# Chunk order in the norm pipeline, and batched, double-buffered building of the slot-to-token table in the routing stage

A Trainium2 kernel in raw Bass, reviewed for correctness before it was run.

## The reference

~~~python
import numpy as np
import jax
import jax.numpy as jnp
def _softmax(x, axis=-1):
    return jax.nn.softmax(x, axis=axis)
def _gelu(x):
    return jax.nn.gelu(x, approximate=True)
def _silu(x):
    return jax.nn.silu(x)
def _sigmoid(x):
    return jax.nn.sigmoid(x)
def _layernorm(x, axis=-1, eps=1e-05):
    m = jnp.mean(x, axis=axis, keepdims=True)
    v = jnp.var(x, axis=axis, keepdims=True)
    return (x - m) / jnp.sqrt(v + eps)
def _scatter_add(tgt, idx, src, axis=0):
    return tgt.at[idx].add(src)
def _segment_sum(src, seg, n):
    return jax.ops.segment_sum(src, seg, n)
kernel_name = 'mk_macaron_d1_jaxref_r8_84358b'
def setup_inputs(seed: int=0):
    np.random.seed(seed)
    _w = jnp.asarray
    def _L0_attn_setup():
        import jax, jax.numpy as jnp
        import numpy as np
        import math
        B, S, D = (2, 512, 128)
        H, HD = (16, 64)
        WIN = 128
        G = 32
        SCALE = 1.0 / math.sqrt(HD)
        def _forward(x, wq, wk, wv, wo, ws1, bs1, ws2, bs2):
            b, s, d = x.shape
            neg = jnp.finfo(x.dtype).min
            h = jax.nn.gelu(x @ ws1 + bs1, approximate=False)
            scores = (h @ ws2 + bs2).squeeze(-1)
            causal_bs = jnp.triu(jnp.ones((b, s), bool), 1)
            scores = jnp.where(causal_bs, neg, scores)
            _, idx = jax.lax.top_k(scores, min(G, s))
            g_tok = jnp.take_along_axis(x, idx[:, :, None], axis=1)
            q = (x @ wq).reshape(b, s, H, HD).transpose(0, 2, 1, 3)
            k = (x @ wk).reshape(b, s, H, HD).transpose(0, 2, 1, 3)
            v = (x @ wv).reshape(b, s, H, HD).transpose(0, 2, 1, 3)
            gk = (g_tok @ wk).reshape(b, -1, H, HD).transpose(0, 2, 1, 3)
            gv = (g_tok @ wv).reshape(b, -1, H, HD).transpose(0, 2, 1, 3)
            nw = s // WIN
            qw = q.reshape(b, H, nw, WIN, HD)
            kw = k.reshape(b, H, nw, WIN, HD)
            vw = v.reshape(b, H, nw, WIN, HD)
            att = jnp.einsum('bhwqd,bhwkd->bhwqk', qw, kw) * SCALE
            cm = jnp.triu(jnp.ones((WIN, WIN), bool), 1)
            att = jnp.where(cm, neg, att)
            p = jax.nn.softmax(att, axis=-1)
            local_out = jnp.einsum('bhwqk,bhwkd->bhwqd', p, vw).reshape(b, H, s, HD)
            gatt = jnp.einsum('bhsd,bhgd->bhsg', q, gk) * SCALE
            gp = jax.nn.softmax(gatt, axis=-1)
            global_out = jnp.einsum('bhsg,bhgd->bhsd', gp, gv)
            out = (local_out + global_out).transpose(0, 2, 1, 3).reshape(b, s, H * HD)
            return out @ wo
        key = jax.random.key(seed)
        ks = jax.random.split(key, 9)
        w = 0.02
        return {'x': jax.random.normal(ks[0], (B, S, D), jnp.float32), 'wq': jax.random.normal(ks[1], (D, H * HD), jnp.float32) * w, 'wk': jax.random.normal(ks[2], (D, H * HD), jnp.float32) * w, 'wv': jax.random.normal(ks[3], (D, H * HD), jnp.float32) * w, 'wo': jax.random.normal(ks[4], (H * HD, D), jnp.float32) * w, 'ws1': jax.random.normal(ks[5], (D, D // 4), jnp.float32) * w, 'bs1': jnp.zeros((D // 4,), jnp.float32), 'ws2': jax.random.normal(ks[6], (D // 4, 1), jnp.float32) * w, 'bs2': jnp.zeros((1,), jnp.float32)}
    _L0_attn_in = _L0_attn_setup()
    def _L0_ffn_setup():
        import jax, jax.numpy as jnp
        import numpy as np
        B, S, H = (2, 256, 128)
        E, I, K = (8, 512, 2)
        def _moe_forward(x, gate_w, wg, wu, wd):
            b, s, h = x.shape
            x_flat = x.reshape(-1, h)
            logits = x_flat @ gate_w.T
            top_v, top_i = jax.lax.top_k(logits, K)
            probs = jax.nn.softmax(top_v.astype(jnp.float32), axis=-1).astype(logits.dtype)
            one_hot = jax.nn.one_hot(top_i, E, dtype=probs.dtype)
            combine = jnp.einsum('tk,tke->et', probs, one_hot)
            def body(acc, ws):
                wge, wue, wde, we = ws
                hidden = jax.nn.silu(x_flat @ wge.T) * (x_flat @ wue.T)
                return (acc + we[:, None] * (hidden @ wde.T), None)
            out, _ = jax.lax.scan(body, jnp.zeros_like(x_flat), (wg, wu, wd, combine))
            return out.reshape(b, s, h)
        key = jax.random.key(seed)
        ks = jax.random.split(key, 5)
        scale_h = 1.0 / np.sqrt(H)
        scale_i = 1.0 / np.sqrt(I)
        x = jax.random.normal(ks[0], (B, S, H), dtype=jnp.float32)
        gate_w = jax.random.normal(ks[1], (E, H), dtype=jnp.float32) * scale_h
        wg = jax.random.normal(ks[2], (E, I, H), dtype=jnp.float32) * scale_h
        wu = jax.random.normal(ks[3], (E, I, H), dtype=jnp.float32) * scale_h
        wd = jax.random.normal(ks[4], (E, H, I), dtype=jnp.float32) * scale_i
        return {'x': x, 'gate_w': gate_w, 'wg': wg, 'wu': wu, 'wd': wd}
    _L0_ffn_in = _L0_ffn_setup()
    _d = {'L0_attn_x': _L0_attn_in['x'], 'L0_attn_wq': _L0_attn_in['wq'], 'L0_attn_wk': _L0_attn_in['wk'], 'L0_attn_wv': _L0_attn_in['wv'], 'L0_attn_wo': _L0_attn_in['wo'], 'L0_attn_ws1': _L0_attn_in['ws1'], 'L0_attn_bs1': _L0_attn_in['bs1'], 'L0_attn_ws2': _L0_attn_in['ws2'], 'L0_attn_bs2': _L0_attn_in['bs2'], 'L0_ffn_gate_w': _L0_ffn_in['gate_w'], 'L0_ffn_wg': _L0_ffn_in['wg'], 'L0_ffn_wu': _L0_ffn_in['wu'], 'L0_ffn_wd': _L0_ffn_in['wd']}
    _x0 = _d['L0_attn_x']
    _d['L0_attn_x'] = jax.random.normal(jax.random.fold_in(jax.random.key(seed), 1), (8, 512, 128), dtype=_x0.dtype)
    del _x0
    return _d
def reference(L0_attn_x, L0_attn_wq, L0_attn_wk, L0_attn_wv, L0_attn_wo, L0_attn_ws1, L0_attn_bs1, L0_attn_ws2, L0_attn_bs2, L0_ffn_gate_w, L0_ffn_wg, L0_ffn_wu, L0_ffn_wd):
    def _L0_attn_ref(x, wq, wk, wv, wo, ws1, bs1, ws2, bs2):
        import jax, jax.numpy as jnp
        import numpy as np
        import math
        B, S, D = (2, 512, 128)
        H, HD = (16, 64)
        WIN = 128
        G = 32
        SCALE = 1.0 / math.sqrt(HD)
        def _forward(x, wq, wk, wv, wo, ws1, bs1, ws2, bs2):
            b, s, d = x.shape
            neg = jnp.finfo(x.dtype).min
            h = jax.nn.gelu(x @ ws1 + bs1, approximate=False)
            scores = (h @ ws2 + bs2).squeeze(-1)
            causal_bs = jnp.triu(jnp.ones((b, s), bool), 1)
            scores = jnp.where(causal_bs, neg, scores)
            _, idx = jax.lax.top_k(scores, min(G, s))
            g_tok = jnp.take_along_axis(x, idx[:, :, None], axis=1)
            q = (x @ wq).reshape(b, s, H, HD).transpose(0, 2, 1, 3)
            k = (x @ wk).reshape(b, s, H, HD).transpose(0, 2, 1, 3)
            v = (x @ wv).reshape(b, s, H, HD).transpose(0, 2, 1, 3)
            gk = (g_tok @ wk).reshape(b, -1, H, HD).transpose(0, 2, 1, 3)
            gv = (g_tok @ wv).reshape(b, -1, H, HD).transpose(0, 2, 1, 3)
            nw = s // WIN
            qw = q.reshape(b, H, nw, WIN, HD)
            kw = k.reshape(b, H, nw, WIN, HD)
            vw = v.reshape(b, H, nw, WIN, HD)
            att = jnp.einsum('bhwqd,bhwkd->bhwqk', qw, kw) * SCALE
            cm = jnp.triu(jnp.ones((WIN, WIN), bool), 1)
            att = jnp.where(cm, neg, att)
            p = jax.nn.softmax(att, axis=-1)
            local_out = jnp.einsum('bhwqk,bhwkd->bhwqd', p, vw).reshape(b, H, s, HD)
            gatt = jnp.einsum('bhsd,bhgd->bhsg', q, gk) * SCALE
            gp = jax.nn.softmax(gatt, axis=-1)
            global_out = jnp.einsum('bhsg,bhgd->bhsd', gp, gv)
            out = (local_out + global_out).transpose(0, 2, 1, 3).reshape(b, s, H * HD)
            return out @ wo
        return _forward(x, wq, wk, wv, wo, ws1, bs1, ws2, bs2)
    def _L0_ffn_ref(x, gate_w, wg, wu, wd):
        import jax, jax.numpy as jnp
        import numpy as np
        B, S, H = (2, 256, 128)
        E, I, K = (8, 512, 2)
        def _moe_forward(x, gate_w, wg, wu, wd):
            b, s, h = x.shape
            x_flat = x.reshape(-1, h)
            logits = x_flat @ gate_w.T
            top_v, top_i = jax.lax.top_k(logits, K)
            probs = jax.nn.softmax(top_v.astype(jnp.float32), axis=-1).astype(logits.dtype)
            one_hot = jax.nn.one_hot(top_i, E, dtype=probs.dtype)
            combine = jnp.einsum('tk,tke->et', probs, one_hot)
            def body(acc, ws):
                wge, wue, wde, we = ws
                hidden = jax.nn.silu(x_flat @ wge.T) * (x_flat @ wue.T)
                return (acc + we[:, None] * (hidden @ wde.T), None)
            out, _ = jax.lax.scan(body, jnp.zeros_like(x_flat), (wg, wu, wd, combine))
            return out.reshape(b, s, h)
        return _moe_forward(x, gate_w, wg, wu, wd)
    x = L0_attn_x
    x = x + 0.5 * _L0_ffn_ref(_layernorm(x, axis=-1), L0_ffn_gate_w, L0_ffn_wg, L0_ffn_wu, L0_ffn_wd)
    x = x + _L0_attn_ref(_layernorm(x, axis=-1), L0_attn_wq, L0_attn_wk, L0_attn_wv, L0_attn_wo, L0_attn_ws1, L0_attn_bs1, L0_attn_ws2, L0_attn_bs2)
    x = x + 0.5 * _L0_ffn_ref(_layernorm(x, axis=-1), L0_ffn_gate_w, L0_ffn_wg, L0_ffn_wu, L0_ffn_wd)
    return x
_drawn_inputs = setup_inputs
def setup_inputs(seed=0):
    import zlib
    import numpy as np
    out = dict(_drawn_inputs(seed))
    spreads = {'L0_attn_bs1': (0.0, 0.8)}
    factors = {'L0_attn_wq': 6.807, 'L0_attn_wk': 7.294, 'L0_attn_ws1': 8.0, 'L0_attn_ws2': 8.0}
    for name, (base, spread) in spreads.items():
        noise = np.random.default_rng([zlib.crc32(name.encode()), seed]).standard_normal(out[name].shape)
        drawn = base * np.exp(spread * noise) if base else spread * noise
        out[name] = jnp.asarray(drawn.astype(out[name].dtype))
    for name, factor in factors.items():
        out[name] = (out[name] * factor).astype(out[name].dtype)
    return out
~~~

## The kernel before

This version passed the check below.

Parts that the change does not touch are left out, as marked.

~~~python
import numpy as np
import concourse.bass as bass
from concourse import mybir
from concourse.alu_op_type import AluOpType as ALU
from contextlib import ExitStack
F32 = mybir.dt.float32
F32R = mybir.dt.float32r
U32 = mybir.dt.uint32
ACT = mybir.ActivationFunctionType
AX = mybir.AxisListType
B, S, D = 8, 512, 128
T = B * S
P = 128
NT = T // P
CH = T // S
TPC = S // P
E, I = 8, 512
J = I // P
H, HD = 16, 64
HP = H * HD // P
WIN = 128
NW = S // WIN
G = 32
SH = D // 4
CAND = B + G
SC = 2 * WIN + 2 * G
KC = NW * (WIN + G)
SLOT_TILES = -(-2 * T // P) + E
WE = 2 * I
EPS = 1e-5
SCALE = 1.0 / HD ** 0.5
TAKEN = float(np.finfo(np.float32).min)
MASKED = float(np.nextafter(np.float32(TAKEN), np.float32(0)))
def hold(eng, buf):
    eng.sem_inc(buf["held"], 1)
START = 1
# ... lines 37 to 53 left out
class Scope:
# ... lines 55 to 68 left out
    def sb(self, name, shape, dt=F32):
        return self.stack.enter_context(self.nc.sbuf_tensor(name, shape, dt))
    def ps(self, name, shape, dt=F32):
        return self.stack.enter_context(self.nc.psum_tensor(name, shape, dt))
    def sem(self, name):
        self.own.append(self.stack.enter_context(self.nc.semaphore(name)))
        return self.own[-1]
def first_stage(nc, sems, buf, dram):
    sc = Scope(nc)
    N = 4
    buf["held"] = sems.enter_context(nc.semaphore("held"))
    with sc:
        w_t = {n: sc.sb(f"{n}_t", [HD, H, D]) for n in ("wq", "wk", "wv", "wo")}
        bank = [sc.ps(f"fold_bank{n}", [P, N, D]) for n in range(8)]
        qk_in, vo_in, loaded, made, hi_done, lo_done = (
            sc.sem(f"fold_{n}") for n in ("qk_in", "vo_in", "loaded", "made", "hi_done", "lo_done"))
        folds = [("qk", "wq", "wk", n) for n in range(0, H, N)] + [("vo", "wv", "wo", n) for n in range(0, H, N)]
        with nc.Block() as block:
            @block.sync
            def _(sp):
# ... lines 89 to 95 left out
            def _(pe):
                for i, (name, a, b, first) in enumerate(folds):
                    pe.wait_ge(qk_in if name == "qk" else vo_in, 32)
                    for n in range(N):
                        last = nc.tensor.matmul(bank[i][:, n, :], w_t[a][:, first + n, :], w_t[b][:, first + n, :],
                                                start=True, stop=True)
                    last.then_inc(made, 1)
            @block.scalar
            def _(act):
# ... lines 105 to 114 left out
def norm_stage(nc, buf, dram, tag, source, use):
    sc = Scope(nc)
    X, ident = buf["X"], buf["ident"]
    UPDATES = TPC if source == "pairs" else 1
    norm, route, attend = use != "store", use == "route", use == "attend"
    with sc:
        x_norm = [sc.sb(f"x_norm{k}{tag}", [P, TPC, D]) for k in range(2)]
        stats = [sc.sb(f"stats{k}{tag}", [P, TPC, 6]) for k in range(2)]
        mean_var = [sc.sb(f"mean_var{k}{tag}", [P, TPC, 2]) for k in range(2)]
        std = [sc.sb(f"std{k}{tag}", [P, TPC]) for k in range(2)]
        rstd = [sc.sb(f"rstd{k}{tag}", [P, TPC]) for k in range(2)]
        xnt = [sc.sb(f"xnt{k}{tag}", [P, S]) for k in range(2)]
        incoming = [sc.sb(f"incoming{k}{tag}", [P, 2 * S]) for k in range(2)]
        eps = sc.sb(f"eps{tag}", [P, 1])
        xnt_ps = [sc.ps(f"xnt_ps{k}{tag}", [P, S]) for k in range(2)]
        lg_ps = [sc.ps(f"lg_ps{k}{tag}", [P, TPC, E]) for k in range(2)]
        names = ["half_added", "x_updated", "stats_done", "aggr_done",
                 "std_done", "rstd_done", "normed", "turned", "hi_done", "lo_done", "xnt_done", "logits_done",
                 "logits_kept", "eps_set", "head_kept"]
        s = {n: sc.sem(f"{n}{tag}") for n in names}
        stored = [sc.sem(f"stored{k}{tag}") for k in range(2)]
        pairs_in = [sc.sem(f"pairs_in{k}{tag}") for k in range(2)]
        pair_of = [incoming[k][:].rearrange("p (t j d) -> p t j d", t=TPC, j=2) for k in range(2)]
        def chunks(eng, first, second, third):
            first(Step(0), 0)
            first(Step(1), 1)
            second(Step(0), 0)
            with eng.Fori(0, CH - 3, 2) as c:
                for k in range(2):
                    first(Step(c, k + 2), k)
                    second(Step(c, k + 1), 1 - k)
                    third(Step(c, k), k)
            second(Step(CH - 1), 1)
            third(Step(CH - 2), 0)
            third(Step(CH - 1), 1)
        def nothing(c, k):
            pass
        def index(c):
            return c.base + c.offset
        start(nc, [*s.values(), *stored])
        with nc.Block() as block:
            @block.sync
            def _(sp):
                row_tiles = (dram["xn"] if norm else dram["out"]).rearrange("(c t p) d -> c p t d", p=P, t=TPC)
                def store(c, k):
                    if route:
                        sp.wait_ge(s["normed"], c.count(TPC, TPC))
                        sp.dma_start(row_tiles[index(c)], x_norm[k][:]).then_inc(stored[k], 16)
                    elif not norm:
                        sp.wait_ge(s["x_updated"], c.count(UPDATES, UPDATES))
                        sp.dma_start(row_tiles[index(c)], X[:, bass.ts(index(c), TPC), :]).then_inc(stored[k], 16)
                chunks(sp, nothing, store, nothing)
                if route or not norm:
                    for k in range(2):
                        sp.wait_ge(stored[k], START + 16 * CH // 2)
            @block.gpsimd
            def _(pool):
                if source == "pairs":
                    for c in range(CH):
                        if c >= 2:
                            pool.wait_ge(s["x_updated"], START + UPDATES * (c - 1))
                        for t in range(TPC):
                            for j in range(2):
                                nc.gpsimd.indirect_dma_start(
                                    pair_of[c % 2][:, t, j, :], None, dram["y"],
                                    bass.IndirectOffsetOnAxis(ap=buf["slot"][:, c * TPC + t, j:j + 1], axis=0))\
                                    .then_inc(pairs_in[c % 2], 16)
            @block.tensor
            def _(pe):
                def turn(c, k):
# ... lines 185 to 188 left out
                    for t in range(TPC):
                        last = nc.tensor.transpose(xnt_ps[k][:, t * P:(t + 1) * P], x_norm[k][:, t, :], ident[:])
                    last.then_inc(s["turned"], 1)
                def logits(c, k):
                    if route:
                        pe.wait_ge(s["xnt_done"], c.count(1, 1))
                        c.wait(pe, s["logits_kept"], 1, -1)
                        for t in range(TPC):
                            last = nc.tensor.matmul(lg_ps[k][:, t, :], xnt[k][:, t * P:(t + 1) * P], buf["gate"][:],
                                                    start=True, stop=True)
                        last.then_inc(s["logits_done"], 1)
                chunks(pe, nothing, turn, logits)
            @block.scalar
            def _(act):
# ... lines 203 to 208 left out
                def keep(c, k):
                    if norm:
                        act.wait_ge(s["turned"], c.count(1, 1))
                    if attend:
                        nc.scalar.copy(buf["xn_hi"][:, bass.ts(index(c), S)], xnt_ps[k][:]).then_inc(s["hi_done"], 1)
                        kx_c = buf["kx"][:, bass.ts(index(c), KC)].rearrange("p (w c) -> p w c", w=NW)
                        nc.scalar.copy(kx_c[:, :, 0:WIN], xnt_ps[k][:].rearrange("p (w c) -> p w c", w=NW))\
                            .then_inc(s["hi_done"], 1)
# ... lines 217 to 219 left out
                if norm:
                    act.wait_ge(s["eps_set"], START + 1)
                chunks(act, root, keep, nothing)
            @block.vector
            def _(dve):
                def update(c, k):
                    if source == "pairs":
                        dve.wait_ge(pairs_in[k], 128 // 2 * c.base + (128 // 2 * (c.offset - k) + 128))
                        for j in range(2):
                            if j:
                                dve.wait_ge(s["half_added"], c.count(TPC, TPC))
                            for t in range(TPC):
                                at = index(c) * TPC + t
                                nc.vector.scalar_tensor_tensor(
                                    X[:, at, :], pair_of[k][:, t, j, :], buf["weight"][:, at, j:j + 1],
                                    X[:, at, :], ALU.mult, ALU.add).then_inc(s["x_updated" if j else "half_added"], 1)
                    if norm:
                        if source:
# ... lines 238 to 247 left out
                def normalise(c, k):
# ... lines 249 to 256 left out
                    if route and (not isinstance(c.base, int) or index(c) >= 2):
                        dve.wait_ge(stored[k], 8 * c.base + (8 * (c.offset - k) + START))
                    for t in range(TPC):
                        nc.vector.tensor_scalar(x_norm[k][:, t, :], X[:, index(c) * TPC + t, :],
                                                mean_var[k][:, t, 0:1], rstd[k][:, t:t + 1],
                                                ALU.subtract, ALU.mult).then_inc(s["normed"], 1)
                    if attend:
                        dve.wait_ge(s["normed"], c.count(TPC, 1))
                        nc.vector.tensor_copy(buf["xn_head"][:, index(c), :], x_norm[k][0:CAND, 0, :])\
                            .then_inc(s["head_kept"], 1)
                def keep(c, k):
                    if attend:
                        dve.wait_ge(s["hi_done"], c.count(2, 2))
                        xn = bass.ts(index(c), S)
                        nc.vector.tensor_tensor(buf["xn_lo"][:, xn], xnt_ps[k][:], buf["xn_hi"][:, xn].bitcast(F32),
                                                ALU.subtract).then_inc(s["lo_done"], 1)
                    if route:
                        dve.wait_ge(s["logits_done"], c.count(1, 1))
                        nc.vector.tensor_copy(buf["logits"][:, bass.ts(index(c), TPC), :], lg_ps[k][:])\
                            .then_inc(s["logits_kept"], 1)
                if norm:
                    nc.vector.memset(eps[:], EPS).then_inc(s["eps_set"], 1)
                chunks(dve, update, normalise, keep)
def route_stage(nc, buf, dram, tag):
    sc = Scope(nc)
    logits = buf["logits"]
    NS = SLOT_TILES
    with sc:
        stage = [sc.sb(f"w_stage{k}{tag}", [P, 3 * I]) for k in range(2)]
        top = sc.sb(f"top{tag}", [P, NT, 8])
        top_i = sc.sb(f"top_i{tag}", [P, NT, 8], U32)
        pick = sc.sb(f"pick{tag}", [P, NT, 2])
        diff = sc.sb(f"diff{tag}", [P, NT])
        e2 = sc.sb(f"e2{tag}", [P, NT])
        den = sc.sb(f"den{tag}", [P, NT])
        soft = sc.sb(f"soft{tag}", [P, NT, 2])
        oh = sc.sb(f"oh{tag}", [P, NT, 2, E])
        member = sc.sb(f"member{tag}", [P, NT, E])
        count = [sc.sb(f"count{k}{tag}", [P, NT, E]) for k in range(2)]
        before = sc.sb(f"before{tag}", [P, NT, E])
        padded = sc.sb(f"padded{tag}", [P, E])
        padded_i = sc.sb(f"padded_i{tag}", [P, E], U32)
        tiles_i = sc.sb(f"tiles_i{tag}", [P, E], U32)
        tiles = sc.sb(f"tiles{tag}", [P, E])
        end = [sc.sb(f"end{k}{tag}", [P, E]) for k in range(2)]
        base = sc.sb(f"base{tag}", [P, E])
        where = sc.sb(f"where{tag}", [P, NT, 2, E])
        slot = sc.sb(f"slot{tag}", [P, NT, 2])
        tile_i = sc.sb(f"tile_i{tag}", [P, NT, 2], U32)
        tile_f = sc.sb(f"tile_f{tag}", [P, NT, 2])
        lane = sc.sb(f"lane{tag}", [P, NT, 2])
        past = sc.sb(f"past{tag}", [1, NS, E])
        owner = sc.sb(f"owner{tag}", [1, NS])
        R = 4
        in_lane = sc.sb(f"in_lane{tag}", [P, R, P], F32R)
        in_tile = sc.sb(f"in_tile{tag}", [P, R, NS], F32R)
        rank_ps = sc.ps(f"rank_ps{tag}", [P, NT, E])
        count_ps = sc.ps(f"count_ps{tag}", [P, NT, E])
        table_ps = sc.ps(f"table_ps{tag}", [P, NS])
        w_in = [sc.sem(f"w_in{k}{tag}") for k in range(2)]
        names = ["w_hi_done", "w_lo_done", "placed", "tabled"]
        s = {n: sc.sem(f"r_{n}{tag}") for n in names}
        consts_in, chain, e2_done, member_done, counted, cleared = (
            sc.sem(f"r_{n}{tag}") for n in ("consts_in", "chain", "e2_done", "member_done", "counted", "cleared"))
        c_lower = sc.sb(f"lower{tag}", [P, P])
        c_ones = sc.sb(f"ones{tag}", [P, P])
        c_iota = sc.sb(f"iota{tag}", [P, P])
        c_token = sc.sb(f"token{tag}", [P, NT])
        c_tile = sc.sb(f"tile_iota{tag}", [1, NS, E])
        zero = sc.sb(f"zero{tag}", [P, P], F32R)
        consts = ((c_lower, "lower"), (c_ones, "ones"), (c_iota, "iota_row"), (c_token, "token"),
                  (c_tile, "iota_tile"))
        def weights(e):
            down = buf["w_down"][:, bass.ts(e, WE)].rearrange("p (j a d) -> p j a d", j=J, a=2)
            return bass.ts(e, WE), down[:, :, 0, :], down[:, :, 1, :]
        def stage_down(k):
            return stage[k][:, WE:].rearrange("p (j d) -> p j d", j=J)
        start(nc, s.values())
        with nc.Block() as block:
            @block.sync
            def _(sp):
                for k in range(2):
                    sp.dma_start(stage[k][:], dram["w_ffn"][k]).then_inc(w_in[k], 16)
                for dst, name in consts:
                    sp.dma_start(dst[:], dram[name]).then_inc(consts_in, 16)
                with sp.Fori(0, E - 3, 2) as e:
                    for k in range(2):
                        sp.wait_ge(s["w_lo_done"], Step(e, k).count(2, 2))
                        sp.dma_start(stage[k][:], dram["w_ffn"][e + (k + 2)]).then_inc(w_in[k], 16)
            @block.scalar
            def _(act):
                def split_hi(e, k):
                    act.wait_ge(w_in[k], 8 * e.base + (8 * (e.offset - k) + 16))
                    up, down_hi, _ = weights(e.base + e.offset)
                    nc.scalar.copy(buf["w_hi"][:, up], stage[k][:, 0:WE]).then_inc(s["w_hi_done"], 1)
                    nc.scalar.copy(down_hi, stage_down(k)).then_inc(s["w_hi_done"], 1)
                for e in range(2):
                    split_hi(Step(e), e)
                act.wait_ge(chain, 2 * NT + 1)
                nc.scalar.activation(e2[:], diff[:], ACT.Exp).then_inc(e2_done, 1)
                with act.Fori(2, E - 1, 2) as e:
                    for k in range(2):
                        split_hi(Step(e, k), k)
            @block.gpsimd
            def _(pool):
                with pool.Fori(0, E - 1, 2) as e:
                    for k in range(2):
                        pool.wait_ge(s["w_hi_done"], Step(e, k).count(2, 2))
                        up, down_hi, down_lo = weights(e + k)
                        nc.gpsimd.tensor_tensor(buf["w_lo"][:, up], stage[k][:, 0:WE], buf["w_hi"][:, up].bitcast(F32),
                                                ALU.subtract).then_inc(s["w_lo_done"], 1)
                        nc.gpsimd.tensor_tensor(down_lo, stage_down(k), down_hi.bitcast(F32), ALU.subtract)\
                            .then_inc(s["w_lo_done"], 1)
            @block.tensor
            def _(pe):
                pe.wait_ge(consts_in, 16 * len(consts))
                pe.wait_ge(member_done, 1)
                nc.tensor.matmul(rank_ps[:], c_lower[:], member[:], start=True, stop=True)
                nc.tensor.matmul(count_ps[:], c_ones[:], member[:], start=True, stop=True).then_inc(counted, 1)
                pe.wait_ge(cleared, 1)
                nc.tensor.matmul(table_ps[:], in_lane[:, 0, :], zero[:, 0:NS], start=True, stop=False, skip_group_check=True)\
                    .then_inc(s["tabled"], R)
                with pe.Fori(0, 2 * NT - R + 1, R) as q:
                    for r in range(R):
                        pe.wait_ge(s["placed"], Step(q, r).count(2, 2))
                        nc.tensor.matmul(table_ps[:], in_lane[:, r, :], in_tile[:, r], start=False, stop=True,
                                         skip_group_check=True).then_inc(s["tabled"], 1)
            @block.vector
            def _(dve):
                n = [0]
                def step(ins):
                    n[0] += 1
                    ins.then_inc(chain, 1)
                def settled():
                    dve.wait_ge(chain, n[0])
                v = nc.vector
                for t in range(NT):
                    step(v.max(top[:, t, :], logits[:, t, :]))
                settled()
                for t in range(NT):
                    step(v.max_index(top_i[:, t, :], top[:, t, :], logits[:, t, :]))
                step(v.tensor_tensor(diff[:], top[:, :, 1], top[:, :, 0], ALU.subtract))
                settled()
                step(v.tensor_copy(pick[:], top_i[:, :, 0:2]))
                settled()
                for k in range(2):
                    step(v.tensor_tensor(oh[:, :, k, :], buf["iota8"][:],
                                         pick[:, :, k:k + 1].broadcast_to([P, NT, E]), ALU.is_equal))
                step(v.memset(zero[:].bitcast(F32), 0.0))
                settled()
                v.tensor_tensor(member[:], oh[:, :, 0, :], oh[:, :, 1, :], ALU.add).then_inc(member_done, 1)
                v.tensor_copy(in_lane[:, 0, :], zero[:].bitcast(F32)).then_inc(cleared, 1)
                dve.wait_ge(e2_done, 1)
                step(v.tensor_scalar_add(den[:], e2[:], 1.0))
                settled()
                step(v.reciprocal(soft[:, :, 0], den[:]))
                settled()
                step(v.tensor_tensor(soft[:, :, 1], e2[:], soft[:, :, 0], ALU.mult))
                settled()
                step(v.tensor_scalar(buf["weight"][:], soft[:], 0.5, None, ALU.mult))
                dve.wait_ge(counted, 1)
                step(v.tensor_copy(count[0][:], count_ps[:]))
                settled()
                src, d = 0, 1
                while d < NT:
                    step(v.tensor_copy(count[1 - src][:, 0:d, :], count[src][:, 0:d, :]))
                    step(v.tensor_tensor(count[1 - src][:, d:, :], count[src][:, d:, :], count[src][:, :-d, :], ALU.add))
                    settled()
                    src, d = 1 - src, 2 * d
                total = count[src]
                step(v.tensor_tensor(before[:], total[:], count_ps[:], ALU.subtract))
                step(v.tensor_scalar_add(padded[:], total[:, NT - 1, :], float(P - 1)))
                settled()
                step(v.tensor_tensor(before[:], rank_ps[:], before[:], ALU.add))
                step(v.tensor_copy(padded_i[:], padded[:]))
                settled()
                step(v.tensor_scalar(tiles_i[:], padded_i[:], P.bit_length() - 1, None, ALU.logical_shift_right))
                settled()
                step(v.tensor_copy(tiles[:], tiles_i[:]))
# ... lines 436 to 440 left out
                    step(v.tensor_copy(end[1 - src][:, 0:d], end[src][:, 0:d]))
                    step(v.tensor_tensor(end[1 - src][:, d:], end[src][:, d:], end[src][:, :-d], ALU.add))
                    settled()
                    src, d = 1 - src, 2 * d
                ends = end[src]
                step(v.tensor_tensor(base[:], ends[:], tiles[:], ALU.subtract))
                dve.wait_ge(consts_in, 16 * len(consts))
                step(v.tensor_tensor(past[:], c_tile[:], ends[0:1].unsqueeze(1).broadcast_to([1, NS, E]), ALU.is_ge))
                settled()
                step(v.tensor_scalar(base[:], base[:], float(P), None, ALU.mult))
                step(v.tensor_reduce(owner[:], past[:], AX.X, ALU.add))
                settled()
                step(v.tensor_scalar(buf["owner"][:], owner[:], float(E - 1), float(WE), ALU.min, ALU.mult))
                step(v.tensor_tensor(before[:], before[:], base[:].unsqueeze(1).broadcast_to([P, NT, E]), ALU.add))
                settled()
                step(v.tensor_tensor(where[:], oh[:], before[:].unsqueeze(2).broadcast_to([P, NT, 2, E]), ALU.mult))
                settled()
                step(v.tensor_reduce(slot[:], where[:], AX.X, ALU.add))
                settled()
                step(v.tensor_copy(buf["slot"][:], slot[:]))
                settled()
                step(v.tensor_scalar(tile_i[:], buf["slot"][:], P.bit_length() - 1, None, ALU.logical_shift_right))
                settled()
                step(v.tensor_copy(tile_f[:], tile_i[:]))
                settled()
                step(v.scalar_tensor_tensor(lane[:], tile_f[:], float(-P), slot[:], ALU.mult, ALU.add))
                settled()
                with dve.Fori(0, NT - R // 2 + 1, R // 2) as t:
                    for r in range(R):
                        q = Step(t, r // 2)
                        dve.wait_ge(s["tabled"], q.count(2, r % 2 + 1))
                        at = t + r // 2
                        tile_of, lane_of = tile_f[:, at, r % 2:r % 2 + 1], lane[:, at, r % 2:r % 2 + 1]
                        v.tensor_scalar(in_lane[:, r, :], c_iota[:], lane_of, None, ALU.is_equal)\
                            .then_inc(s["placed"], 1)
                        v.tensor_scalar(in_tile[:, r, :], c_iota[:, 0:NS], tile_of, c_token[:, bass.ds(at, 1)],
                                        ALU.is_equal, ALU.mult).then_inc(s["placed"], 1)
                dve.wait_ge(s["tabled"], START + R + 2 * NT)
                step(v.tensor_copy(buf["row_in"][:], table_ps[:]))
def ffn_stage(nc, buf, dram, tag):
    sc = Scope(nc)
    ident, w_hi, w_lo, w_down = buf["ident"], buf["w_hi"], buf["w_lo"], buf["w_down"]
    NS = SLOT_TILES
    M = 4
    with sc:
        x_in = [sc.sb(f"x_in{m}{tag}", [P, D]) for m in range(M)]
        xt_hi = [sc.sb(f"xt_hi{k}{tag}", [D, P], F32R) for k in range(2)]
        xt_lo = [sc.sb(f"xt_lo{k}{tag}", [D, P], F32R) for k in range(2)]
        silu = [sc.sb(f"silu{k}{tag}", [P, I]) for k in range(2)]
        hid = [sc.sb(f"hid{k}{tag}", [P, I]) for k in range(2)]
        ht_hi = [sc.sb(f"ht_hi{k}{tag}", [P, J, P], F32R) for k in range(2)]
        ht_lo = [sc.sb(f"ht_lo{k}{tag}", [P, J, P], F32R) for k in range(2)]
        y_out = [sc.sb(f"y_out{m}{tag}", [P, D]) for m in range(M)]
        gate_ps = [sc.ps(f"gate_ps{k}{tag}", [P, I]) for k in range(2)]
        up_ps = [sc.ps(f"up_ps{k}{tag}", [P, I]) for k in range(2)]
        xt_ps = sc.ps(f"xt_ps{tag}", [D, P])
        ht_ps = sc.ps(f"ht_ps{tag}", [P, J, P])
        y_ps = [sc.ps(f"y_ps{k}{tag}", [P, 2, D]) for k in range(2)]
        gathered = [sc.sem(f"gathered{m}{tag}") for m in range(M)]
        stored = [sc.sem(f"y_stored{m}{tag}") for m in range(M)]
        names = ["x_turned", "x_hi_done", "x_lo_done", "gate_ready", "up_ready", "silu_done", "hid_done", "h_turned",
                 "h_hi_done", "h_lo_done", "y_ready", "y_kept"]
        s = {n: sc.sem(f"f_{n}{tag}") for n in names}
        def tiles(eng, make, turn_h, finish, turn_x):
            turn_x(Step(0), 0)
            turn_x(Step(1), 1)
            make(Step(0), 0)
            def step(i, m, first=False, left=3):
                if left > 1:
                    make(i.after(1), (m + 1) % M)
# ... lines 511 to 513 left out
                if not first:
                    finish(i.after(-1), (m - 1) % M)
            step(Step(0), 0, first=True)
            with eng.Fori(0, NS - 2 * M + 1, M) as i:
                for m in range(1, M + 1):
                    step(Step(i, m), m % M)
            for left in range(M - 1, 0, -1):
                step(Step(NS - left), M - left, left=left)
            finish(Step(NS - 1), M - 1)
        def nothing(i, m):
            pass
        start(nc, [*s.values(), *stored])
        with nc.Block() as block:
            @block.sync
            def _(sp):
# ... lines 529 to 533 left out
                for m in range(M):
                    sp.wait_ge(stored[m], START + 16 * NS // M)
            @block.gpsimd
            def _(pool):
                for i in range(NS):
                    if i >= M:
                        pool.wait_ge(s["x_turned"], START + i - M + 1)
                    nc.gpsimd.indirect_dma_start(
                        x_in[i % M][:], None, dram["xn"],
                        bass.IndirectOffsetOnAxis(ap=buf["row_in"][:, i:i + 1], axis=0)).then_inc(gathered[i % M], 16)
            @block.tensor
            def _(pe):
# ... lines 546 to 550 left out
                def make(i, m):
                    k = m % 2
                    at = pe.value_load(buf["owner"][0:1, bass.ds(i.base + i.offset, 1)])
                    at = at.with_bounds(min_val=0, max_val=(E - 1) * WE)
                    pe.reg_mov(kept[m], at)
                    pe.wait_ge(s["x_lo_done"], i.count(1, 1))
                    i.wait(pe, s["hid_done"], 1, -1)
                    for n, (out, ready) in enumerate(((gate_ps[k], "gate_ready"), (up_ps[k], "up_ready"))):
                        w = bass.ds(at + n * I, I)
                        nc.tensor.matmul(out[:], xt_hi[k][:], w_hi[:, w], start=True, stop=False)
                        nc.tensor.matmul(out[:], xt_hi[k][:], w_lo[:, w], start=False, stop=False)
                        nc.tensor.matmul(out[:], xt_lo[k][:], w_hi[:, w], start=False, stop=True)\
                            .then_inc(s[ready], 1)
                def turn_h(i, m):
                    pe.wait_ge(s["hid_done"], i.count(1, 1))
                    i.wait(pe, s["h_lo_done"], 1)
                    for j in range(J):
                        last = nc.tensor.transpose(ht_ps[:, j, :], hid[m % 2][:, j * P:(j + 1) * P], ident[:])
                    last.then_inc(s["h_turned"], 1)
                def finish(i, m):
                    k = m % 2
# ... lines 572 to 574 left out
                    for j in range(J):
# ... lines 576 to 579 left out
                        last = nc.tensor.matmul(y_ps[k][:, 0, :], ht_lo[k][:, j, :], hi, start=False, stop=j == J - 1,
                                                skip_group_check=True)
                    last.then_inc(s["y_ready"], 1)
                tiles(pe, make, turn_h, finish, turn_x)
            @block.scalar
# ... lines 585 to 599 left out
            def _(dve):
# ... lines 601 to 614 left out
                def finish(i, m):
                    dve.wait_ge(s["y_ready"], i.count(1, 1))
                    if not isinstance(i.base, int) or i.offset + i.base >= M:
                        dve.wait_ge(stored[m], 4 * i.base + (4 * (i.offset - m) + START))
                    nc.vector.tensor_reduce(y_out[m][:], y_ps[m % 2][:].rearrange("p a d -> p d a"), AX.X, ALU.add)\
                        .then_inc(s["y_kept"], 1)
                tiles(dve, make, turn_h, finish, turn_x)
def select_stage(nc, buf, dram):
    sc = Scope(nc)
    with sc:
# ... lines 625 to 650 left out
        with nc.Block() as block:
            @block.sync
            def _(sp):
                sp.dma_start(ws1[:], dram["ws1"]).then_inc(loaded, 16)
                sp.dma_start(bs1[:], dram["bs1"].unsqueeze(1)).then_inc(loaded, 16)
                sp.dma_start(ws2[:], dram["ws2"]).then_inc(loaded, 16)
                sp.dma_start(bs2[:], dram["bs2"].partition_broadcast(B)).then_inc(loaded, 16)
# ... lines 658 to 665 left out
            def _(pe):
                pe.wait_ge(loaded, 96)
                nc.tensor.matmul(hid_ps[:], ws1[:], kx[:, :, 0, 0:B], start=True, stop=True).then_inc(hid_ready, 1)
                pe.wait_ge(gelu_done, 1)
                for j in range(B):
                    last = nc.tensor.matmul(score_ps[:, j:j + 1], hid[:, :, j], ws2[:], start=True, stop=True)
                last.then_inc(score_ready, 1)
                pe.wait_ge(wide_done, 1)
                nc.tensor.matmul(idx_ps[:], ones[:], wide[:], start=True, stop=True).then_inc(idx_ready, 1)
                pe.wait_ge(onehot_done, 1)
                for b in range(B):
                    last = nc.tensor.matmul(xg_ps[:, b, :], buf["xn_head"][:, b, :], onehot[:, b, :],
                                            start=True, stop=True)
                last.then_inc(xg_ready, 1)
            @block.scalar
            def _(act):
# ... lines 682 to 688 left out
            def _(dve):
# ... lines 690 to 710 left out
                nc.vector.tensor_scalar(onehot[:], idx_ps[:].rearrange("p (b g) -> p b g", b=B), iota_p[:], None,
                                        ALU.is_equal).then_inc(onehot_done, 1)
                dve.wait_ge(xg_hi_done, 1)
                step(nc.vector.tensor_tensor(xg_lo[:], xg_ps[:], xg_hi[:].bitcast(F32), ALU.subtract))
                step(nc.vector.tensor_copy(kx[:, :, :, WIN:], xg_ps[:].unsqueeze(2).broadcast_to([D, B, NW, G])))
def global_values_stage(nc, buf):
    sc = Scope(nc)
    N = 4
# ... lines 719 to 748 left out
def attention_stage(nc, buf, dram):
# ... lines 750 to 752 left out
    GH = 4
    with sc:
# ... lines 755 to 789 left out
        with nc.Block() as block:
# ... lines 791 to 806 left out
            def _(pe):
                def three(out, a_hi, a_lo, b_hi, b_lo, ready, passes):
# ... lines 809 to 811 left out
                    if n == 2:
                        last.then_inc(ready, 1)
                def project_q(u, hp, h, vo_made, passes=range(3)):
                    if 0 in passes:
# ... lines 816 to 824 left out
                def first_vo():
                    for half in range(2):
                        pe.wait_ge(x_in[half], 32)
                    for w in range(NW):
                        if w >= 2:
                            pe.wait_ge(s["vo_kept"], START + w - 1)
                        project_vo(0, w)
                def project(u, hp):
                    for h in range(2):
                        project_q(u, hp, h, START + NW)
                def score(u, hp):
                    pe.wait_ge(s["q_kept"], u.count(2, 2))
                    for w in range(NW):
# ... lines 838 to 845 left out
                        if w % 2 == 1:
                            last.then_inc(s["scored"], 1)
                def turn_local(u, hp, half):
                    pe.wait_ge(s["prob_done"], u.count(4, 2 * half + 2))
                    pe.wait_ge(s["turn_kept"], u.count(3, half))
                    for i in range(4):
                        w, h = 2 * half + i // 2, i % 2
                        last = nc.tensor.transpose(turn[:, i * WIN:(i + 1) * WIN],
                                                   prob[hp % 2][:, w, h * WIN:(h + 1) * WIN], ident[:])
                    last.then_inc(s["turned"], 1)
                def turn_global(u, hp):
                    pe.wait_ge(s["turn_kept"], u.count(3, 2))
                    hold(pe, buf)
                    for w in range(NW):
                        last = nc.tensor.transpose(turn[0:2 * G, w * WIN:(w + 1) * WIN],
                                                   prob[hp % 2][:, w, 2 * WIN:SC], ident[:])
                    last.then_inc(s["turned"], 1)
                def mix_values(u, hp):
                    pe.wait_ge(s["turn_kept"], u.count(3, 3))
                    pe.wait_ge(s["vo_kept"], u.count(2, NW - 2 * (hp % 2)))
                    if hp == 0:
                        pe.wait_ge(s["x_added"], START + u.base // HP)
                    first = hp == 0
                    values = vo[hp // 2 % 2]
                    for w in range(NW):
# ... lines 871 to 873 left out
                        last = nc.tensor.matmul(o_ps[:, w, :], pt_glob[:, w, :],
                                                gvo[:, bass.ds((u.base + u.offset) * D, D)],
                                                start=False, stop=True, skip_group_check=True)
                    last.then_inc(s["mixed"], 1)
                def mix(u, hp, ahead):
                    if ahead:
# ... lines 880 to 902 left out
            def _(act):
# ... lines 904 to 910 left out
                def first_vo():
                    for w in range(NW):
                        act.wait_ge(s["vo_ready"], START + w + 1)
                        keep_vo(0, w)
                def exp(u, hp, half):
# ... lines 916 to 948 left out
            def _(dve):
# ... lines 950 to 955 left out
                def shift(u, hp, half):
# ... lines 957 to 962 left out
                    nc.vector.tensor_tensor(local, scores, mask[:].unsqueeze(1).unsqueeze(1)
                                            .broadcast_to([P, 2, 2, WIN]), ALU.add).then_inc(s["masked"], 1)
                    nc.vector.tensor_reduce(g_stat(top), g_scores, AX.X, ALU.max).then_inc(s["top_done"], 1)
                    dve.wait_ge(s["masked"], u.count(2, half + 1))
# ... lines 967 to 1013 left out
def macaron(nc, dram):
    with ExitStack() as keep:
        def sb(name, shape, dt=F32, stack=keep):
            return stack.enter_context(nc.sbuf_tensor(name, shape, dt))
# ... lines 1018 to 1030 left out
        dram["xn"] = nc.dram_tensor("xn_rows", [T, D], F32).ap()
        dram["y"] = nc.dram_tensor("y_rows", [SLOT_TILES * P, D], F32).ap()
# ... lines 1033 to 1056 left out
def kernel(**inputs):
# ... lines 1058 to 1085 left out
    dram = {n: nc.dram_tensor(f"in_{n}", v.shape, mybir.dt.from_np(v.dtype), kind="ExternalInput").ap()
            for n, v in arrays.items()}
    dram["out"] = nc.dram_tensor("out_x", [T, D], F32, kind="ExternalOutput").ap()
# ... lines 1089 to 1092 left out
~~~

## The change

The norm pipeline now drains chunk c before it normalises chunk c+1, so logits and the kept copies leave PSUM sooner. The routing stage no longer builds its one-hot operands one (tile, choice) pair at a time with two small `tensor_scalar` ops. Three wide `tensor_tensor` ops cover four token tiles and both choices, and eight matmuls then accumulate into `table_ps` behind one semaphore step. Two buffers of `in_lane` and `in_tile` let VectorE fill one while TensorE reads the other, and the clearing matmul now uses `zero` for both operands.

~~~diff
--- before.py
+++ after.py
@@ -141,12 +141,12 @@
             second(Step(0), 0)
             with eng.Fori(0, CH - 3, 2) as c:
                 for k in range(2):
                     first(Step(c, k + 2), k)
+                    third(Step(c, k), k)
                     second(Step(c, k + 1), 1 - k)
-                    third(Step(c, k), k)
+            third(Step(CH - 2), 0)
             second(Step(CH - 1), 1)
-            third(Step(CH - 2), 0)
             third(Step(CH - 1), 1)
         def nothing(c, k):
             pass
         def index(c):
@@ -307,15 +307,15 @@
         lane = sc.sb(f"lane{tag}", [P, NT, 2])
         past = sc.sb(f"past{tag}", [1, NS, E])
         owner = sc.sb(f"owner{tag}", [1, NS])
         R = 4
-        in_lane = sc.sb(f"in_lane{tag}", [P, R, P], F32R)
-        in_tile = sc.sb(f"in_tile{tag}", [P, R, NS], F32R)
+        in_lane = [sc.sb(f"in_lane{k}{tag}", [P, R, 2, P], F32R) for k in range(2)]
+        in_tile = [sc.sb(f"in_tile{k}{tag}", [P, R, 2, NS], F32R) for k in range(2)]
         rank_ps = sc.ps(f"rank_ps{tag}", [P, NT, E])
         count_ps = sc.ps(f"count_ps{tag}", [P, NT, E])
         table_ps = sc.ps(f"table_ps{tag}", [P, NS])
         w_in = [sc.sem(f"w_in{k}{tag}") for k in range(2)]
-        names = ["w_hi_done", "w_lo_done", "placed", "tabled"]
+        names = ["w_hi_done", "w_lo_done", "tile_found", "placed", "tabled"]
         s = {n: sc.sem(f"r_{n}{tag}") for n in names}
         consts_in, chain, e2_done, member_done, counted, cleared = (
             sc.sem(f"r_{n}{tag}") for n in ("consts_in", "chain", "e2_done", "member_done", "counted", "cleared"))
         c_lower = sc.sb(f"lower{tag}", [P, P])
@@ -373,15 +373,18 @@
                 pe.wait_ge(member_done, 1)
                 nc.tensor.matmul(rank_ps[:], c_lower[:], member[:], start=True, stop=True)
                 nc.tensor.matmul(count_ps[:], c_ones[:], member[:], start=True, stop=True).then_inc(counted, 1)
                 pe.wait_ge(cleared, 1)
-                nc.tensor.matmul(table_ps[:], in_lane[:, 0, :], zero[:, 0:NS], start=True, stop=False, skip_group_check=True)\
-                    .then_inc(s["tabled"], R)
-                with pe.Fori(0, 2 * NT - R + 1, R) as q:
-                    for r in range(R):
-                        pe.wait_ge(s["placed"], Step(q, r).count(2, 2))
-                        nc.tensor.matmul(table_ps[:], in_lane[:, r, :], in_tile[:, r], start=False, stop=True,
-                                         skip_group_check=True).then_inc(s["tabled"], 1)
+                nc.tensor.matmul(table_ps[:], zero[:], zero[:, 0:NS], start=True, stop=False, skip_group_check=True)\
+                    .then_inc(s["tabled"], 2)
+                with pe.Fori(0, NT // R - 1, 2) as t:
+                    for k in range(2):
+                        pe.wait_ge(s["placed"], Step(t, k).count(2, 2))
+                        for q in range(2 * R):
+                            last = nc.tensor.matmul(table_ps[:], in_lane[k][:, q // 2, q % 2, :],
+                                                    in_tile[k][:, q // 2, q % 2, :], start=False, stop=True,
+                                                    skip_group_check=True)
+                        last.then_inc(s["tabled"], 1)
             @block.vector
             def _(dve):
                 n = [0]
                 def step(ins):
@@ -401,12 +404,11 @@
                 settled()
                 for k in range(2):
                     step(v.tensor_tensor(oh[:, :, k, :], buf["iota8"][:],
                                          pick[:, :, k:k + 1].broadcast_to([P, NT, E]), ALU.is_equal))
-                step(v.memset(zero[:].bitcast(F32), 0.0))
+                v.memset(zero[:].bitcast(F32), 0.0).then_inc(cleared, 1)
                 settled()
                 v.tensor_tensor(member[:], oh[:, :, 0, :], oh[:, :, 1, :], ALU.add).then_inc(member_done, 1)
-                v.tensor_copy(in_lane[:, 0, :], zero[:].bitcast(F32)).then_inc(cleared, 1)
                 dve.wait_ge(e2_done, 1)
                 step(v.tensor_scalar_add(den[:], e2[:], 1.0))
                 settled()
                 step(v.reciprocal(soft[:, :, 0], den[:]))
@@ -464,19 +466,24 @@
                 step(v.tensor_copy(tile_f[:], tile_i[:]))
                 settled()
                 step(v.scalar_tensor_tensor(lane[:], tile_f[:], float(-P), slot[:], ALU.mult, ALU.add))
                 settled()
-                with dve.Fori(0, NT - R // 2 + 1, R // 2) as t:
-                    for r in range(R):
-                        q = Step(t, r // 2)
-                        dve.wait_ge(s["tabled"], q.count(2, r % 2 + 1))
-                        at = t + r // 2
-                        tile_of, lane_of = tile_f[:, at, r % 2:r % 2 + 1], lane[:, at, r % 2:r % 2 + 1]
-                        v.tensor_scalar(in_lane[:, r, :], c_iota[:], lane_of, None, ALU.is_equal)\
+                at_once = [P, R, 2, NS]
+                with dve.Fori(0, NT // R - 1, 2) as t:
+                    for k in range(2):
+                        dve.wait_ge(s["tabled"], Step(t, k).count(1, 1))
+                        tiles_of = bass.ds(R * t + R * k, R)
+                        v.tensor_tensor(in_tile[k][:], c_iota[:, 0:NS].unsqueeze(1).unsqueeze(1).broadcast_to(at_once),
+                                        tile_f[:, tiles_of, :].unsqueeze(3).broadcast_to(at_once), ALU.is_equal)\
+                            .then_inc(s["tile_found"], 1)
+                        v.tensor_tensor(in_lane[k][:], c_iota[:].unsqueeze(1).unsqueeze(1).broadcast_to([P, R, 2, P]),
+                                        lane[:, tiles_of, :].unsqueeze(3).broadcast_to([P, R, 2, P]), ALU.is_equal)\
                             .then_inc(s["placed"], 1)
-                        v.tensor_scalar(in_tile[:, r, :], c_iota[:, 0:NS], tile_of, c_token[:, bass.ds(at, 1)],
-                                        ALU.is_equal, ALU.mult).then_inc(s["placed"], 1)
-                dve.wait_ge(s["tabled"], START + R + 2 * NT)
+                        dve.wait_ge(s["tile_found"], Step(t, k).count(1, 1))
+                        v.tensor_tensor(in_tile[k][:], in_tile[k][:].bitcast(F32),
+                                        c_token[:, tiles_of].unsqueeze(2).unsqueeze(3).broadcast_to(at_once), ALU.mult)\
+                            .then_inc(s["placed"], 1)
+                dve.wait_ge(s["tabled"], START + 2 + NT // R)
                 step(v.tensor_copy(buf["row_in"][:], table_ps[:]))
 def ffn_stage(nc, buf, dram, tag):
     sc = Scope(nc)
     ident, w_hi, w_lo, w_down = buf["ident"], buf["w_hi"], buf["w_lo"], buf["w_down"]
~~~

## The check

The check is the build for the chip, then a run in the instruction-level simulator with its race detector on. The run must end, and the outputs must be finite and agree with the reference within bounds. The ways it can end:

A. it passes
B. a data race: two accesses to the same memory (SBUF, PSUM or DRAM) that nothing orders, a PSUM bank conflict among them
C. a semaphore race: a wait that different increments can meet, or an increment or clear that is not ordered with a wait and can change what the wait sees
D. deadlock or hang: instructions wait on each other for ever, whether the build finds the cycle, the simulator stops, or the run times out
E. NaN or inf turns up in an output or on the way
F. wrong values: finite, but they differ from the reference by more than the check allows
G. a read of memory that was never written or still holds another tile's data, or an access out of bounds
H. the build refuses the kernel: no space, an operand or instruction that the hardware rules do not allow, or a check of the builder such as low-precision accumulation
I. the chip stops the program with an error

## The review, before the run

Riskiest first: the `tabled`/`placed` handshake. Here NT = 32 and R = 4, so there are 8 groups. `Fori(0, NT // R - 1, 2)` gives t = 0, 2, 4, 6 on both engines, and the group is g = t + k.

**`tabled`.** It starts at START = 1 and the clearing matmul adds 2. Each group's last matmul adds 1.
- Before it writes group g, VectorE waits for `Step(t, k).count(1, 1)`, which is START + g + 1.
- Groups 0 and 1 pass after the clear. Group 2 needs START + 3, so group 0's matmuls have finished. That is exact for two buffers.
- The final wait, START + 2 + 8, equals the total. TensorE completes in order, so the increment on `last` covers all eight matmuls.

**`placed`.** VectorE adds 2 per group, one for `in_lane` and one for the finished `in_tile`. TensorE waits for START + 2g + 2. The unscaled `in_tile` write increments only `tile_found`, so TensorE cannot start on half-built data.

**`tile_found`.** It is in `names`, so `start(nc, s.values())` raises it to START. VectorE waits for START + g + 1 before the in-place multiply. That closes the same-engine read-after-write, which the Trainium skill (VectorE: DVE Perf Modes) says program order alone does not make safe.

**Buffer reuse.** The `tabled` wait precedes all three writes of a group. It also orders them after the multiply of group g-2, by way of `placed` and the matmuls.

**`zero` and `cleared`.** The memset increments `cleared` and TensorE waits for 1 before reading. Its only reader is now that matmul. `zero` was already an F32R operand written through `bitcast(F32)`, so using it as stationary too brings no new kind of producer. Taking the memset off `chain` shifts only counts after 2·NT + 1, the one literal another engine waits for. `settled()` follows `n[0]`.

**PSUM.** The clear covers all 72 columns on 128 partitions, so later `start=False` matmuls accumulate. By the Trainium skill (PSUM), a start clears bits over the whole bank. No accumulation is open in rank or count, even if they shared that bank.

**Indices and shapes.** `bass.ds(R * t + R * k, R)` ends at 24 + 4 + 4 = 32, in bounds. Operands have three free dimensions, as `where` with the broadcast `before` already has. Innermost step 0 is already used by `pick`. Matmul operands are contiguous [128, 128] and [128, 72].

**Numerics.** The one-hot is 0 or 1, and multiplying by `c_token` gives the values the fused op gave. Each slot gets at most one nonzero term. Token and lane indices agree at (tile, choice).

**Space.** `in_lane` grows from 2 KiB to 8 KiB per partition, and `in_tile` from 1.1 to 4.5 KiB. Visible routing buffers come to about 44 KiB, with 96 KiB of expert weights and 16 KiB of X. That is well under 208 KiB unless the hidden persistent buffers are very large.

**Norm pipeline deadlock.** VectorE now runs update(c+2), keep(c), normalise(c+1).
- keep(c) needs logits(c) or `hi_done`(c). These need turn(c), hence normalise(c), which is earlier in VectorE's order.
- TensorE runs logits(c) then turn(c+1). logits(c) needs ScalarE's keep(c), which comes before root(c+3).
- root(c+2) needs update(c+2), already issued. There is no cycle.
- The tail keeps this order.

**Norm pipeline reuse.** keep and logits only move earlier against second(c+1). For every reuse of `x_norm`, `xnt`, `xnt_ps` or `lg_ps` two chunks on, the earlier reader still comes first. `turn(c+1)` now also follows keep(c) through `normed`, so logits(c+1) cannot meet keep(c) even if the two `lg_ps` tiles share a bank.

Least trust: the allocation total and the hidden waits at the head of `turn` and `normalise`. The new order weakens nothing they could rely on.

A 91%, B 2%, C 1%, D 2%, E 0.5%, F 1%, G 0.5%, H 2%, I 0%.
Forecast: A.

## The result

The version passed the check.

## Why

The version passed, and so did the one before it. Each place examined below is closed by a line of the code. None of the slips below was built: not run.

**Two buffers against `tabled`.** `Fori(0, NT // R - 1, 2)` is `Fori(0, 7, 2)`, so t is 0, 2, 4, 6. With two values of k this makes eight groups on both engines.
- The semaphore starts at START, the clearing matmul adds 2, and the last matmul of each group adds 1.
- Group g waits for START + g + 1 through `Step(t, k).count(1, 1)`. Groups 0 and 1 may start after the clear. Group 2 needs group 0's matmuls finished, because both use buffer 0.
- The end wait, `START + 2 + NT // R`, is START + 10, the full total.

The credit of 2 is the number of buffers. Had the old credit R = 4 stayed, group 2 would have passed at once and overwritten operands that TensorE might still read. The end wait would also have been met after six groups. A credit of 1 would have left the total at START + 9 and the end wait unmet for ever.

**Finished operands against `placed`.** The lane one-hot adds 1 and the multiplied tile one-hot adds 1. TensorE waits for START + 2g + 2. The first, unscaled write of `in_tile[k]` counts only on `tile_found`. Had it counted on `placed`, TensorE could have started on a table without token numbers.

**The in-place multiply.** It reads what the same engine has just written. `dve.wait_ge(s["tile_found"], Step(t, k).count(1, 1))` orders the two. Without that wait, only issue order and the one `in_lane` op between them separate write and read.

**The clearing matmul.** It now takes `zero` for both operands. The memset raises `cleared`, and `pe.wait_ge(cleared, 1)` stands before the matmul. Removing the `in_lane` copy leaves no other VectorE reader of `zero`, so taking the memset off `chain` exposes nothing. ScalarE's literal wait, `2 * NT + 1`, counts only steps before the memset.

**Values.** The old op compared and multiplied in one instruction. The new pair compares, giving 0 or 1, then multiplies by the same `c_token` column. The result written to the F32R tile is the same number. `bass.ds(R * t + R * k, R)` ends at 32 on the last group, which is NT.

**Order in the norm pipeline.** The loop bound is CH - 3 = 5, so c is 0, 2, 4. The calls before the loop, the loop and the tail together still give `first`, `second` and `third` for all eight chunks once each. VectorE now does keep(c) before normalise(c+1), and TensorE does logits(c) before the transposes of c+1. Both orders come from the one function `chunks`, so they changed together.

Suppose TensorE alone had kept the old order in a norm stage that routes. Its transposes of c+1, which need VectorE's normalise(c+1), would have stood before logits(c). VectorE's keep(c), waiting on `logits_done`, would have stood before that normalise. TensorE would have waited for VectorE and VectorE for TensorE.

**What stays open.** The heads of `turn` and `normalise` and the persistent allocations are in lines left out. The pass shows that they fit and agree, but not by what margin. Nothing shown measures whether the change is faster.

## On a chip

On ordering, a chip run rests on the same semaphores, since the code puts one between every write and read examined above; no chip run is shown. Speed is open: the Trainium skill (SBUF — State Buffer) says a VectorE instruction with two SBUF inputs contends with a GpSimd instruction that reads SBUF, and the new wide `tensor_tensor` ops can overlap GpSimd's `w_lo` subtractions in the same stage.

## The review in hindsight

The forecast was right. The deciding step was the count "Group 2 needs START + 3, so group 0's matmuls have finished. That is exact for two buffers", together with the match of the final wait to the total. Keeping `tile_found` apart from `placed` closed another possible fault.

One statement is looser than the code. The review says ScalarE's keep(c) "comes before root(c+3)". In `chunks`, ScalarE runs root(c+1), keep(c), root(c+2), so keep(c) already comes before root(c+2). The tighter order makes the no-cycle argument stronger and changes nothing in the outcome.

The review also left the reason why both engines changed order together implicit. It lies in the single shared function `chunks`. The allocation total and the hidden waits were named as the least certain places, which was fair, since the lines shown cannot settle them.

## What to carry to other kernels

When single steps are batched into groups with two buffers, recount the starting credit, the per-group increment and the final wait together; where group g waits for START + g + 1, as here, a credit above the number of buffers can let a buffer be overwritten while it is still read, and a final wait that differs from the full total is met too early or not at all. When one fused op is split into a write and an in-place update, check that the update waits for the first write and that the consumer's count cannot be met before the update is done; here the first write has its own semaphore. When pipeline stages are reordered, check that every engine takes its order from the same place, then trace each wait to the instruction that satisfies it, and check that nothing before that instruction on its engine depends in turn on the waiting one.
